# A change to a kernel

A Trainium2 kernel in raw Bass. Each change is traced through the code before it is run; then its result is given, and at the end why.

## The inputs

The reference program's inputs, by name, type and shape:

~~~text
L0_attn_x: float32 [1, 2048, 128]
L0_attn_w_qkv: float32 [128, 384]
L0_attn_w_o: float32 [128, 128]
L0_attn_log_scale: float32 [16]
L0_ffn_w1: float32 [512, 128]
L0_ffn_b1: float32 [512]
L0_ffn_w2: float32 [128, 512]
L0_ffn_b2: float32 [128]
L1_attn_W_q: float32 [128, 128]
L1_attn_W_k: float32 [128, 128]
L1_attn_W_v: float32 [128, 128]
L1_attn_W_o: float32 [128, 128]
L1_ffn_w_gate: int32 [384, 128]
L1_ffn_w_up: int32 [384, 128]
L1_ffn_w_down: int32 [128, 384]
~~~

## The kernel

This version passes the check below. Parts that the changes do not touch are left out, as marked.

~~~python
from contextlib import ExitStack
import numpy as np
import concourse.bass as bass
from concourse import mybir
FP32, BF16, I32 = mybir.dt.float32, mybir.dt.bfloat16, mybir.dt.int32
ALU = mybir.AluOpType
ACT = mybir.ActivationFunctionType
AX = mybir.AxisListType
P = 128
T, D = 2048, 128
H, DH = 16, 8
NT = T // P
BLK = 512
TPB = BLK // P
NB = T // BLK
TPU = 2
NU = NT // TPU
HG = 4
NG = H // HG
ROWS = 64
MROW = 48
VW = 32
HID0, HID1 = 512, 384
C0, C1 = HID0 // P, HID1 // P
EPS = 1e-5
SCALE = float(DH) ** -0.5
NEG = -1e30
FIRST = [sum(TPB * (q + 1) for q in range(b)) for b in range(NB + 1)]
STEPS = FIRST[NB]
LEAD = 20
HEAD = STEPS - LEAD
LAG = 2
NSLOT = 16
S_BANKS, E_BANKS, O_BANK, X_BANK = 0, 4, 6, 7
AT_BANKS, WO_BANKS = (0, 1, 2, 4), (3, 3, 3, 5)
TURNING = (4, 5, 7)
def block_of(step):
    return max(b for b in range(NB) if FIRST[b] <= step)
def rope_frequencies():
    gamma = np.asarray((14.134725142, 21.022039639, 25.01085758, 30.424876126), np.float32)
    inv0 = np.float32(1.0) / (gamma / gamma[0])
    inv1 = np.float32(10000.0) ** (np.float32(-2.0) * np.arange(DH // 2, dtype=np.float32) / np.float32(DH))
    return [float(v) for v in inv0], [float(v) for v in inv1.astype(np.float32)]
def wait(eng, sem, value):
    eng.wait_ge(sem, value)
    eng.sem_inc(wait.passed, 1)
class Chain:
    def __init__(self, eng, sem):
        self.eng, self.sem, self.n = eng, sem, 0
    def __call__(self, ins):
        self.n += 1
        ins.then_inc(self.sem, 1)
        self.eng.wait_ge(self.sem, self.n)
    def mark(self, ins):
        self.n += 1
        ins.then_inc(self.sem, 1)
        return self.n
def build(nc, x_in, w_qkv, w_o0, log_scale, w1, b1, w2, b2, w_q, w_k, w_v, w_o1, w_gate, w_up, w_down, out):
    ctx = ExitStack()
    with ctx:
        def sb(name, shape, dt):
            return ctx.enter_context(nc.sbuf_tensor(name, shape, dt))
        def sem(name):
            return ctx.enter_context(nc.semaphore(name))
        X = sb("x_res", [P, NT, D], FP32)
        XN = sb("x_norm", [P, NT, D], FP32)
        ATT = XN
        VX = sb("v_all", [P, NT, H, DH + 1], FP32)
        QKA = sb("q_and_k_all", [P, 2, H // 2, T], BF16)
        QA, KA = QKA[:, 0], QKA[:, 1]
# ... lines 71 to 73 left out
        VG = sb("v_group", [P, NT, HG, VW], FP32)
        WORK = sb("work", [P, 11264], FP32)
        SIN = sb("sin", [P, 2, NT, H * DH // 2], FP32)
        COS = sb("cos", [P, 2, NT, H * DH // 2], FP32)
        WQKV = sb("w_qkv_sb", [P, 2, 3 * D], FP32)
        WO = sb("w_o_sb", [P, 2, D], FP32)
        W1T = sb("w1_t", [P, HID0], FP32)
        W2T = sb("w2_t", [P, C0, D], FP32)
        WGT = sb("w_gate_t", [P, HID1], FP32)
        WUT = sb("w_up_t", [P, HID1], FP32)
        WDT = sb("w_down_t", [P, C1, D], FP32)
        B1 = sb("b1_sb", [P, C0], FP32)
        B2 = sb("b2_sb", [P, D], FP32)
        IDF = sb("ident_f", [P, P], FP32)
        IDB = sb("ident_b", [P, P], BF16)
        CM = sb("causal_b", [P, P], BF16)
        STAT = sb("ln_stat", [P, NT, 6], FP32)
        MV = sb("ln_mv", [P, NT, 2], FP32)
        VAR = sb("ln_var", [P, NT], FP32)
        ROOT = sb("ln_root", [P, NT], FP32)
        RSTD = sb("ln_rstd", [P, NT], FP32)
        MX = sb("max_parts", [P, NB, TPB, HG], FP32)
        NM = sb("neg_max", [P, TPB * HG], FP32)
        NR = sb("neg_max_rest", [P, 2, TPB * HG], FP32)
        MP = sb("neg_max_bf", [P, TPB, HG, 3], BF16)
        MT = sb("neg_max_rows", [HG * 3, 2, BLK], BF16)
        RD = sb("o_recip", [P, TPB, HG], FP32)
        PS = ctx.enter_context(nc.psum_tensor("ps", [P, 8, 512], FP32))
        def bank(n):
            return PS[:, n, :]
        def bank_bf(n):
            return PS[:, n, :].bitcast(BF16)
        def work(at, n):
            return WORK[:, at:at + n]
        PR = WORK[:, 0:NSLOT * BLK].rearrange("p (s n) -> p s n", s=NSLOT)
        OT = work(NSLOT * BLK, BLK)
# ... lines 110 to 113 left out
        wait.passed = sem("waits_passed")
# ... lines 115 to 122 left out
        POSI = sb("positions_i", [P, NT], I32)
        POSF = sb("positions_f", [P, NT], FP32)
        TH0 = sb("angles_unscaled", [P, NT, DH // 2], FP32)
        ESC = sb("exp_log_scale", [P, H], FP32)
        AL = sb("mean_abs", [P, 2, C0], FP32)
        SG1, SG2 = SIN[:, 1].rearrange("p i m -> p (i m)")[:, 0:512], COS[:, 1].rearrange("p i m -> p (i m)")[:, 0:512]
        WI = [w.rearrange("p (c n) -> p c n", c=C1) for w in (WGT[:, :], WUT[:, :])] + [WDT[:, :, :]]
        TURNED = [[WQKV[:, 1, n * P:(n + 1) * P] for n in range(3)] + [WO[:, 1, :]],
# ... lines 131 to 147 left out
        def load_biases(act):
            act.dma_start(ESC[:, :], log_scale.rearrange("(a n) -> a n", a=1).broadcast_to([P, H])).then_inc(ld_b, 16)
            act.wait_ge(ld_b, 16)
            act.activation(ESC[:, :], ESC[:, :], ACT.Exp).then_inc(scale_ready, 1)
            act.dma_start(B1[:, :], b1.rearrange("(c p) -> p c", p=P), allow_slow_non_contiguous=True).then_inc(ld_b, 16)
            act.dma_start(B2[:, :], b2.rearrange("(a n) -> a n", a=1).broadcast_to([P, D])).then_inc(ld_b, 16)
        def constants(pool):
            pool.iota(POSI[:, :], pattern=[[P, NT]], base=0, channel_multiplier=1).then_inc(pool_chain, 1)
            for m in (IDF, IDB, CM):
                pool.memset(m[:, :], 0.0).then_inc(pool_chain, 1)
            pool.wait_ge(pool_chain, 4)
            for m in (IDF, IDB):
                pool.affine_select(out=m[:, :], in_=m[:, :], compare_op=ALU.not_equal, fill=1.0,
                                   base=0, pattern=[[-1, P]], channel_multiplier=1).then_inc(ident_ready, 1)
            pool.affine_select(out=CM[:, :], in_=CM[:, :], compare_op=ALU.is_ge, fill=NEG,
                               base=0, pattern=[[-1, P]], channel_multiplier=1).then_inc(ident_ready, 1)
        def angles(eng, link, layer):
# ... lines 165 to 173 left out
            if layer == 0:
                eng.wait_ge(scale_ready, 1)
                e = ESC[:, :].unsqueeze(1).unsqueeze(3).broadcast_to([P, NT, H, DH // 2])
                link(eng.tensor_tensor(th4, t0, e, ALU.mult))
            else:
                link(eng.tensor_copy(th4, t0))
            magic = 1.5 * 2.0 ** 23
            link(eng.tensor_scalar(k, th, float(1 / (2 * np.pi)), magic, ALU.mult, ALU.add))
            eng.tensor_scalar(k, k, magic, None, ALU.subtract).then_inc(turns_ready, 1)
        def reduce_angles(dve, link, layer):
            th, k = (v[:, layer].rearrange("p i m -> p (i m)") for v in (SIN, COS))
            dve.wait_ge(turns_ready, layer + 1)
            c1 = 6.28125
            c2 = float(np.float32(np.round((2 * np.pi - c1) * 2 ** 21) / 2 ** 21))
            c3 = float(np.float32(2 * np.pi - c1 - c2))
            for c in (c1, c2, c3):
                link(dve.scalar_tensor_tensor(out=th, in0=k, scalar=-c, in1=th, op0=ALU.mult, op1=ALU.add))
            dve.tensor_scalar(th, th, 3.1415925, -3.1415925, ALU.min, ALU.max).then_inc(theta_ready, 1)
        def sines(act, layer):
            th, k = (v[:, layer].rearrange("p i m -> p (i m)") for v in (SIN, COS))
            act.wait_ge(theta_ready, layer + 1)
            act.activation(k, th, ACT.Sin, scale=0.5).then_inc(sin_ready, 1)
            act.activation(th, th, ACT.Sin).then_inc(sin_ready, 1)
        def cosines(eng, link, layer):
            k = COS[:, layer].rearrange("p i m -> p (i m)")
            eng.wait_ge(sin_ready, 2 * layer + 2)
            link(eng.tensor_tensor(k, k, k, ALU.mult))
            eng.tensor_scalar(k, k, -2.0, 1.0, ALU.mult, ALU.add).then_inc(tables, 1)
        def prepare_weights(dve, link):
# ... lines 203 to 205 left out
            for n, (s, red) in enumerate(((W1T[:, :].rearrange("p (c n) -> p c n", c=C0), P),
# ... lines 207 to 210 left out
                g2 = SG2.rearrange("p (c n) -> p c n", c=c)
                link(dve.tensor_reduce(al, s, AX.X, ALU.add, apply_absolute_value=True))
                link(dve.tensor_scalar(al, al, 1.0 / red, None, ALU.mult))
                link(dve.tensor_scalar(g1, s, 0.0, None, ALU.is_gt))
# ... lines 215 to 220 left out
        def turn_weights(pe, n):
            pe.wait_ge(ld_w, 16 * 10)
            if n >= 1:
                pe.wait_ge(raw_ready, 1)
            if n >= 4:
                pe.wait_ge(w_kept, n - 3)
            for c, src in enumerate(TURNED[n]):
                last = pe.transpose(PS[:, n % 4, c * P:(c + 1) * P], src, IDF[:, :])
            last.then_inc(w_turned, 1)
        def keep_weights(dve, n):
            dve.wait_ge(w_turned, n + 1)
            if n == 0:
                dve.tensor_copy(WQKV[:, 1, :], PS[:, 0, 0:3 * D])
                dve.tensor_copy(WO[:, 1, :], PS[:, 0, 3 * D:4 * D]).then_inc(w_kept, 1)
            else:
                dst = (W1T[:, :], W2T[:, :, :].rearrange("p c n -> p (c n)"), WGT[:, :], WUT[:, :],
                       WDT[:, :, :].rearrange("p c n -> p (c n)"))[n - 1]
                dve.tensor_copy(dst, PS[:, n % 4, 0:dst.shape[1]]).then_inc(w_kept, 1)
        def row_statistics(dve, link, blocks, var_ready, loaded=None):
            ts = slice(TPB * blocks[0], TPB * (blocks[-1] + 1))
            for b in blocks:
                if loaded:
                    dve.wait_ge(loaded[b], 16)
                for i in range(TPB * b, TPB * (b + 1)):
                    n = link.mark(dve.bn_stats(STAT[:, i, :], X[:, i, :]))
            dve.wait_ge(link.sem, n)
            for i in range(ts.start, ts.stop):
                m = link.mark(dve.bn_aggr(MV[:, i, :], STAT[:, i, :]))
            dve.wait_ge(link.sem, m)
            dve.tensor_scalar(VAR[:, ts], MV[:, ts, 1], EPS, None, ALU.add).then_inc(var_ready, 1)
        def root(act, n, blocks, var_ready, root_ready):
            ts = slice(TPB * blocks[0], TPB * (blocks[-1] + 1))
            act.wait_ge(var_ready, n)
            act.activation(ROOT[:, ts], VAR[:, ts], ACT.Sqrt).then_inc(root_ready, 1)
        def invert_roots(dve, link, n, blocks, root_ready):
            ts = slice(TPB * blocks[0], TPB * (blocks[-1] + 1))
            dve.wait_ge(root_ready, n)
            link(dve.reciprocal(RSTD[:, ts], ROOT[:, ts]))
            link(dve.tensor_tensor(ROOT[:, ts], RSTD[:, ts], RSTD[:, ts], ALU.mult))
            link(dve.tensor_tensor(ROOT[:, ts], ROOT[:, ts], VAR[:, ts], ALU.mult))
            link(dve.tensor_scalar(ROOT[:, ts], ROOT[:, ts], -0.5, 1.5, ALU.mult, ALU.add))
            link(dve.tensor_tensor(RSTD[:, ts], RSTD[:, ts], ROOT[:, ts], ALU.mult))
        def normalise_rows(dve, b):
            for i in range(TPB * b, TPB * (b + 1)):
                last = dve.tensor_scalar(XN[:, i, :], X[:, i, :], MV[:, i, 0:1], RSTD[:, i:i + 1],
                                         ALU.subtract, ALU.mult)
            return last
        def attention(layer):
            L = f"l{layer}_"
            p1_loaded = [sem(f"{L}max_operands{b}") for b in range(NB)]
            p2_loaded = [sem(f"{L}operands{b}") for b in range(NB)]
            m_written = [sem(f"{L}max_rows{b}") for b in range(NB)]
            v_loaded = sem(L + "v_group")
            s_full, s_read = sem(L + "scores_full"), sem(L + "scores_read")
            nm_ready, nm_chain, mp_ready = sem(L + "neg_max"), sem(L + "split_chain"), sem(L + "max_split")
            m_turned, m_kept = sem(L + "max_turned"), sem(L + "max_kept")
            e_full, e_done, masked = sem(L + "exp_in"), sem(L + "exp_done"), sem(L + "masked")
            pv_done, o_kept, o_turned = sem(L + "pv_done"), sem(L + "o_kept"), sem(L + "o_turned")
            recip, o_ready, normed = sem(L + "recip"), normalised[layer], att_normed[layer]
            turned, kept = sem(L + "xn_turned"), sem(L + "xn_kept")
            qkv_ready, qk_kept, v_kept = sem(L + "qkv_ready"), sem(L + "qk_kept"), sem(L + "v_kept")
            chain, rotated, rest1, rest2 = sem(L + "op_chain"), sem(L + "rotated"), sem(L + "rest1"), sem(L + "rest2")
            high, mid, low, doubled = sem(L + "high"), sem(L + "mid"), sem(L + "low"), sem(L + "doubled")
            edge, stacked, stored = sem(L + "edge"), sem(L + "stacked"), sem(L + "stacks_stored")
            QK = work(0, NU * 512).rearrange("p (u t a n) -> p u t a n", u=NU, t=TPU, a=2)
            ROT = [work(4096 + 512 * n, 512) for n in range(2)]
            tmp = [work(5120 + 256 * n, 256).rearrange("p (a t m) -> p t a m", t=TPU, a=2) for n in range(4)]
            R1, R2 = work(6144, 512), work(6656, 512)
            ASM = [work(7168 + 2048 * n, 2048).bitcast(BF16).rearrange("p (a t h c) -> p a t h c", t=TPU, a=2, h=H)
                   for n in range(2)]
            XNV = VG[:, :, :, :].rearrange("p i j c -> p (i j c)")
            def rows_of(v):
                return v.rearrange("p (r d) -> p r d", d=DH)
            def asm_rows(u, n):
                return ASM[u % 2].rearrange("p a t h c -> p (a t h) c")[:, :, DH * n:DH * (n + 1)]
            def part(u, a, n):
                return ASM[u % 2][:, a].rearrange("p t h c -> p (t h) c")[:, :, DH * n:DH * (n + 1)]
            def words(u, a):
                return ASM[u % 2][:, a].rearrange("p t h c -> p (t h) c").bitcast(I32)\
                    .rearrange("p r (n w) -> p r n w", w=DH // 2)
            BESIDE = {2: range(0, 1), 3: range(1, 3), 4: range(3, 4), 5: range(4, 6), 6: range(6, 8), 7: range(8, 12)}
            BEHIND = range(12, LEAD)
            M_END = {FIRST[b + 1] - 1: b for b in range(NB)}
            PREPARE = 22
            TURN_WEIGHTS = {23: (0,), 28: (1, 2, 3), 29: (4, 5)}
            TURN_ATT, PROJECT_ATT = {31: 0, 33: 1, 35: 2}, {32: 0, 34: 1, 36: 2}
            M_TURN, O_TURN, O_KEEP = 2, 4, 2
            def max_step(t):
                b = block_of(t)
                c, q = divmod(t - FIRST[b], TPB)
                return b, c, q, (BLK if c < b else P * (q + 1))
            def exp_step(s):
                b = block_of(s)
                kt = s - FIRST[b]
                return b, kt, P * max(0, kt - TPB * b)
            def beside(g, s, nxt):
                return (g, s + LEAD) if s < HEAD else (nxt, s - HEAD) if nxt is not None else None
            def maxima_ended(g, s, nxt, ago):
                t = s + LEAD - ago
                who, t = (g, t) if t < STEPS else (nxt, t - STEPS)
                return (who, M_END[t]) if t in M_END and who is not None else None
            def block_ended(g, s, prev, ago):
                t = s - ago
                who, t = (g, t) if t >= 0 else (prev, t + STEPS)
                return (who, M_END[t]) if t in M_END and who is not None else None
            def drive(eng, step):
                for s in range(HEAD):
                    step(0, s, None, None)
                with eng.Fori(0, NG - 1) as g:
                    for s in range(HEAD, STEPS):
                        step(g, s, None, g + 1)
                    for s in range(HEAD):
                        step(g + 1, s, g, None)
                for s in range(HEAD, STEPS):
                    step(NG - 1, s, None, None)
            def wait_for(eng, sem, value):
                if not (isinstance(value, int) and value <= 0):
                    if eng.engine in (mybir.EngineType.Pool, mybir.EngineType.SP):
                        wait(eng, sem, value)
                    else:
                        eng.wait_ge(sem, value)
            USES = []
            for s in range(STEPS):
                USES += [(s, "exp", j) for j in range(HG)]
                USES += [(s, "max", M_END[e]) for e in M_END if (e - LEAD + M_TURN - s) % STEPS == 0]
                USES += [(s, "out", M_END[e]) for e in M_END if (e + O_TURN - s) % STEPS == 0]
            assert len(USES) % len(TURNING) == 0
            def turning_bank(s, kind, n):
                return TURNING[USES.index((s % STEPS, kind, n)) % len(TURNING)]
            def max_bank(g, b):
                at = FIRST[b + 1] - 1 - LEAD + M_TURN
                return X_BANK if isinstance(g, int) and g == 0 and at < 0 else turning_bank(at, "max", b)
            def out_bank(b):
                return turning_bank(FIRST[b + 1] - 1 + O_TURN, "out", b)
            def bank_free(g, s, kind, n, prev):
                at = USES.index((s, kind, n)) - len(TURNING)
                while True:
                    if at < 0 and prev is None:
                        return e_done, 0
                    s, kind, n = USES[at % len(USES)]
                    before = 0 if at >= 0 else -1
                    if kind == "exp":
                        return e_done, g * (4 * STEPS) + (before * 4 * STEPS + 4 * s + n + 1)
                    if kind == "max":
                        ahead = 1 if s >= HEAD + M_TURN else 0
                        if not (isinstance(g, int) and g + before + ahead == NG):
                            return m_kept, g * NB + ((before + ahead) * NB + n + 1)
                    if kind == "out":
                        behind = 1 if s < O_TURN else 0
                        if not (isinstance(g, int) and g + before - behind < 0):
                            return o_ready, g * NB + ((before - behind) * NB + n + 1)
                    at -= len(TURNING)
            def sync(sp):
                if layer == 0:
                    load_inputs(sp)
                def load_max(g, b):
                    cols = slice(BLK * b, BLK * (b + 1))
                    for j in range(HG):
                        rows = slice(ROWS * (j % 2), ROWS * (j % 2) + 32)
                        sp.dma_start(QK1[32 * j:32 * j + 32, :, cols],
                                     QKA[rows, :, bass.ds(g * 2 + j // 2, 1), cols].squeeze(2)).then_inc(p1_loaded[b], 16)
                def load_exp(g, b):
                    cols = slice(BLK * b, BLK * (b + 1))
                    for j in range(2):
                        rows = slice(ROWS * j, ROWS * (j + 1))
                        sp.dma_start(K2[rows, j:HG:2, cols], KA[rows, bass.ds(g * 2, 2), cols]).then_inc(p2_loaded[b], 16)
                    sp.dma_start(Q2[:, :, cols], QA[:, bass.ds(g * 2, 2), cols]).then_inc(p2_loaded[b], 16)
                def write_max(g, b):
                    wait_for(sp, m_kept, g * NB + (b + 1))
                    wait_for(sp, p2_loaded[b], g * 48 + 48)
                    for j in range(HG):
                        at = ROWS * (j % 2) + MROW
                        sp.dma_start(Q2[at:at + 3, j // 2, BLK * b:BLK * (b + 1)], MT[3 * j:3 * j + 3, b % 2, :])\
                          .then_inc(m_written[b], 16)
                for b in range(NB):
                    sp.wait_ge(stored, 8 * (b + 1))
                    load_max(0, b)
                    if b == NB - 1:
                        write_max(0, 0)
                    sp.wait_ge(zeroed, 1)
                    load_exp(0, b)
                write_max(0, 1)
                with sp.Fori(0, NG - 1) as g:
                    write_max(g, 2)
                    for b in range(NB):
                        wait_for(sp, s_full, g * (2 * STEPS) + 2 * (FIRST[NB - 1] + TPB * (b + 1)))
                        load_max(g + 1, b)
                    write_max(g, 3)
                    for b in range(NB):
                        wait_for(sp, e_full, g * (4 * STEPS) + 4 * (FIRST[NB - 1] + TPB * (b + 1)))
                        load_exp(g + 1, b)
                        if b < 2:
                            write_max(g + 1, b)
                write_max(NG - 1, 2)
                write_max(NG - 1, 3)
                for b in range(NB):
                    sp.wait_ge(p1_loaded[b], 64 * NG)
                    sp.wait_ge(p2_loaded[b], 48 * NG)
                    sp.wait_ge(m_written[b], 64 * NG)
            def tensor(pe):
                def maxima(g, t, pairs=(0, 1)):
                    b, c, q, w = max_step(t)
                    if t == FIRST[b] and 0 in pairs:
                        wait_for(pe, p1_loaded[b], g * 64 + 64)
                    at = P * (TPB * b + q)
                    for pair in pairs:
                        wait_for(pe, s_read, g * (2 * STEPS) + (2 * t + pair - 1))
                        for j in (2 * pair, 2 * pair + 1):
                            rows = slice(32 * j, 32 * j + 32)
                            last = pe.matmul(PS[:, S_BANKS + j, 0:w], QK1[rows, 0, at:at + P],
                                             QK1[rows, 1, BLK * c:BLK * c + w], start=True, stop=(c < b))
                        if c == b:
                            for j in (2 * pair, 2 * pair + 1):
                                last = pe.matmul(PS[:, S_BANKS + j, w - P:w], IDB[:, :], CM[:, :],
                                                 start=False, stop=True)
                        last.then_inc(s_full, 1)
                def turn_max(g, b, at=None):
                    wait_for(pe, mp_ready, g * NB + (b + 1))
                    if at is None:
                        wait_for(pe, m_kept, b)
                    else:
                        wait_for(pe, *bank_free(*at))
                    for q in range(TPB):
                        last = pe.transpose(bank_bf(max_bank(g, b))[0:3 * HG, q * P:(q + 1) * P],
                                            MP[:, q, :, :].rearrange("p j n -> p (j n)"), IDB[:, :])
                    last.then_inc(m_turned, 1)
                def scores(g, s, j, prev):
                    b, kt, q0 = exp_step(s)
                    if kt == 0 and j == 0:
                        wait_for(pe, p2_loaded[b], g * 48 + 48)
                        wait_for(pe, m_written[b], g * 64 + 64)
                    wait_for(pe, *bank_free(g, s, "exp", j, prev))
                    pe.matmul(PS[:, turning_bank(s, "exp", j), 0:BLK - q0], K2[:, j, kt * P:(kt + 1) * P],
                              Q2[:, j // 2, BLK * b + q0:BLK * (b + 1)], start=True, stop=True).then_inc(e_full, 1)
                def product(g, s):
                    b, kt, q0 = exp_step(s)
                    if kt == 0:
                        wait_for(pe, o_kept, g * NB + b)
                        wait_for(pe, v_loaded, g * NB + (b + 1))
                    wait_for(pe, e_done, g * (4 * STEPS) + 4 * (s + 1))
                    if kt >= TPB * b:
                        wait_for(pe, masked, g * NT + (kt + 1))
                    for j in range(HG):
                        last = pe.matmul(PS[VW * j:VW * (j + 1), O_BANK, q0:BLK], VG[:, kt, j, :],
                                         PR[:, (4 * s + j) % NSLOT, 0:BLK - q0],
                                         start=(kt == 0), stop=(kt == TPB * (b + 1) - 1))
                    last.then_inc(pv_done, 1)
                def turn_output(g, b, at=None):
                    wait_for(pe, o_kept, g * NB + (b + 1))
                    if at is not None:
                        wait_for(pe, *bank_free(*at))
                    for q in range(TPB):
                        last = pe.transpose(PS[:, out_bank(b), q * P:(q + 1) * P], OT[:, q * P:(q + 1) * P], IDF[:, :])
                    last.then_inc(o_turned, 1)
                def lead(g, t):
                    maxima(g, t)
                    if t - M_TURN in M_END:
                        turn_max(g, M_END[t - M_TURN])
                def step(g, s, prev, nxt):
                    at = beside(g, s, nxt)
                    scores(g, s, 0, prev)
                    if at:
                        maxima(*at, (0,))
                    scores(g, s, 1, prev)
                    if s >= LAG:
                        product(g, s - LAG)
                    elif prev is not None:
                        product(prev, STEPS + s - LAG)
                    scores(g, s, 2, prev)
                    if at:
                        maxima(*at, (1,))
                    scores(g, s, 3, prev)
                    if who := maxima_ended(g, s, nxt, M_TURN):
                        turn_max(*who, (g, s, "max", who[1], prev))
                    if who := block_ended(g, s, prev, O_TURN):
                        turn_output(*who, (g, s, "out", who[1], prev))
                    if isinstance(g, int) and g == NG - 1 and s >= HEAD:
                        if s == PREPARE:
                            pe.wait_ge(s_read, NG * 2 * STEPS)
                        if layer == 0:
                            for n in TURN_WEIGHTS.get(s, ()):
                                turn_weights(pe, n)
                        if s in TURN_ATT:
                            pe.wait_ge(w_kept, len(TURNED))
                            turn_attention(pe, layer, TURN_ATT[s])
                        if s in PROJECT_ATT:
                            project_attention(pe, layer, PROJECT_ATT[s])
                def turn(b):
                    pe.wait_ge(normed, b + 1)
                    if b >= 2:
                        pe.wait_ge(kept, b - 1)
                    for t in range(TPB):
                        last = pe.transpose(PS[:, O_BANK + b % 2, t * P:(t + 1) * P], XN[:, TPB * b + t, :], IDF[:, :])
                    last.then_inc(turned, 1)
                def project(u):
                    pe.wait_ge(kept, u // 2 + 1)
                    if u >= 2:
                        pe.wait_ge(v_kept, u - 1)
                    for t in range(TPU):
                        at = P * (TPU * u + t)
                        last = pe.matmul(PS[:, TPU * (u % 2) + t, 0:3 * D], XNV[:, at:at + P], WQKV[:, layer, :],
                                         start=True, stop=True)
                    last.then_inc(qkv_ready, 1)
                def stack(u):
                    pe.wait_ge(low, u + 1)
                    pe.wait_ge(doubled, u + 1)
                    pe.wait_ge(edge, min(4, 3 + u))
                    for f in range(4):
                        n = 4 * u + f
                        if n >= 3:
                            pe.wait_ge(stored, n - 2)
                        for k in range(4):
                            for t in range(TPU):
                                h = 8 * (f % 2) + 2 * k
                                last = pe.transpose(
                                    bank_bf(E_BANKS + n % 3)[:, (TPU * k + t) * P:(TPU * k + t + 1) * P],
                                    ASM[u % 2][:, f // 2, t, h:h + 2, :].rearrange("p h c -> p (h c)"), IDB[:, :])
                        last.then_inc(stacked, 1)
                pe.wait_ge(ident_ready, 3)
                turn(0)
                turn(1)
                pe.wait_ge(ld_qkv, 16)
                project(0)
                project(1)
                turn(2)
                project(2)
                project(3)
                turn(3)
                for u in range(NU):
                    if u == 0:
                        for n in range(4, NU):
                            project(n)
                    stack(u)
                    for t in BESIDE.get(u, ()):
                        lead(0, t)
                for t in BEHIND:
                    lead(0, t)
                pe.wait_ge(stored, 4 * NU)
                pe.wait_ge(m_kept, 2)
                drive(pe, step)
                for s in range(STEPS - LAG, STEPS):
                    product(NG - 1, s)
                pe.wait_ge(o_ready, NG * NB - 1)
                pe.wait_ge(m_kept, NG * NB)
                turn_output(NG - 1, NB - 1)
            def vector(dve):
                def reduce(g, t):
                    b, c, q, w = max_step(t)
                    if t == FIRST[b]:
                        wait_for(dve, nm_ready, g * NB + b)
                    for pair in range(2):
                        wait_for(dve, s_full, g * (2 * STEPS) + (2 * t + pair + 1))
                        dve.tensor_reduce(MX[:, c, q, 2 * pair:2 * pair + 2],
                                          PS[:, S_BANKS + 2 * pair:S_BANKS + 2 * pair + 2, 0:w], AX.X, ALU.max)\
                           .then_inc(s_read, 1)
                    if t in M_END:
                        wait_for(dve, s_read, g * (2 * STEPS) + 2 * (t + 1))
                        wait_for(dve, mp_ready, g * NB + b)
                        dve.tensor_reduce(NM[:, :], MX[:, 0:b + 1, :, :].rearrange("p c q j -> p (q j) c"),
                                          AX.X, ALU.max, negate=True).then_inc(nm_ready, 1)
                def keep_max(g, b):
                    wait_for(dve, m_turned, g * NB + (b + 1))
                    before = g * 64 + (64 if b >= 2 else 0)
                    wait_for(dve, m_written[(b - 2) % NB], before)
                    dve.tensor_copy(MT[:, b % 2, :], bank_bf(max_bank(g, b))[0:3 * HG, 0:BLK]).then_inc(m_kept, 1)
                def normalise(g, b):
                    wait_for(dve, o_turned, g * NB + (b + 1))
                    o = bank(out_bank(b)).rearrange("p (q j c) -> p q j c", q=TPB, j=HG)
                    dve.reciprocal(RD[:, :, :], o[:, :, :, DH]).then_inc(recip, 1)
                    wait_for(dve, recip, g * NB + (b + 1))
                    dst = ATT[:, TPB * b:TPB * (b + 1), bass.ds(g * (HG * DH), HG * DH)]
                    dve.tensor_tensor(dst.rearrange("p q (j d) -> p q j d", d=DH), o[:, :, :, 0:DH],
                                      RD[:, :, :].unsqueeze(3).broadcast_to([P, TPB, HG, DH]), ALU.mult)\
                       .then_inc(o_ready, 1)
                def lead(g, t):
                    reduce(g, t)
                    if t - M_TURN in M_END:
                        keep_max(g, M_END[t - M_TURN])
                def step(g, s, prev, nxt):
                    if at := beside(g, s, nxt):
                        reduce(*at)
                    if at := maxima_ended(g, s, nxt, M_TURN):
                        keep_max(*at)
                    if at := block_ended(g, s, prev, O_TURN):
                        normalise(*at)
                    if isinstance(g, int) and g == NG - 1 and s >= HEAD:
                        if layer == 0 and s == PREPARE:
                            prepare_weights(dve, Chain(dve, dve_chain))
                        if layer == 0 and s == max(TURN_WEIGHTS):
                            for n in range(len(TURNED)):
                                keep_weights(dve, n)
                        if s in PROJECT_ATT:
                            keep_attention(dve, layer, PROJECT_ATT[s])
                            add_attention(dve, link, layer, PROJECT_ATT[s])
                def rotate(u):
                    dve.wait_ge(qk_kept, u + 1)
                    x1, x2 = (QK[:, u].rearrange("p t a (m two) -> p t a m two", two=2)[:, :, :, :, n] for n in (0, 1))
                    y1, y2 = (ROT[u % 2].rearrange("p (a t m two) -> p t a m two", a=2, t=TPU, two=2)[:, :, :, :, n]
                              for n in (0, 1))
                    cos, sin = (v[:, layer, TPU * u:TPU * (u + 1), :].unsqueeze(2).broadcast_to([P, TPU, 2, D // 2])
                                for v in (COS, SIN))
                    if u >= 1:
                        dve.wait_ge(rotated, u)
                    dve.tensor_tensor(tmp[0], x1, cos, ALU.mult)
                    dve.tensor_tensor(tmp[1], x2, sin, ALU.mult)
                    dve.tensor_tensor(tmp[2], x1, sin, ALU.mult)
                    link(dve.tensor_tensor(tmp[3], x2, cos, ALU.mult))
                    dve.tensor_tensor(y1, tmp[0], tmp[1], ALU.subtract)
                    dve.tensor_tensor(y2, tmp[2], tmp[3], ALU.add).then_inc(rotated, 1)
                link = Chain(dve, chain)
                if layer == 0:
                    row_statistics(dve, link, range(NB), var_ready[0], ld_x)
                    invert_roots(dve, link, 1, range(NB), root_ready[0])
                    for b in range(NB):
                        normalise_rows(dve, b).then_inc(normed, 1)
                        if b == 0:
                            reduce_angles(dve, link, 0)
                else:
                    invert_roots(dve, link, 2, (NB - 1,), root_ready[2])
                    normalise_rows(dve, NB - 1).then_inc(normed, 1)
# ... lines 641 to 643 left out
                rotate(0)
                for u in range(NU):
                    dve.wait_ge(high, u + 1)
                    if u >= 1:
                        dve.wait_ge(rest2, u)
                    dve.tensor_tensor(rows_of(R1), rows_of(ROT[u % 2]), asm_rows(u, 0), ALU.subtract).then_inc(rest1, 1)
                    if u + 1 < NU:
                        rotate(u + 1)
                    dve.wait_ge(mid, u + 1)
# ... lines 653 to 655 left out
                    for t in BESIDE.get(u - 1, ()):
                        lead(0, t)
                for t in (*BESIDE[NU - 1], *BEHIND):
                    lead(0, t)
                drive(dve, step)
                normalise(NG - 1, NB - 1)
            def scalar(act):
                def keep_output(g, b):
                    wait_for(act, pv_done, g * STEPS + FIRST[b + 1])
                    wait_for(act, o_turned, g * NB + b)
                    act.activation(OT[:, :], bank(O_BANK), ACT.Copy).then_inc(o_kept, 1)
                def step(g, s, prev, nxt):
                    b, kt, q0 = exp_step(s)
                    wait_for(act, pv_done, g * STEPS + (s - NSLOT // HG + 1))
                    for j in range(HG):
                        e = 4 * s + j
                        wait_for(act, e_full, g * (4 * STEPS) + (e + 1))
                        act.activation(PR[:, e % NSLOT, 0:BLK - q0], PS[:, turning_bank(s, "exp", j), 0:BLK - q0],
                                       ACT.Exp, scale=SCALE).then_inc(e_done, 1)
                        if j == 1 and (at := block_ended(g, s, prev, O_KEEP)):
                            keep_output(*at)
                def keep_turned(b):
                    act.wait_ge(turned, b + 1)
                    act.activation(XNV[:, BLK * b:BLK * (b + 1)], bank(O_BANK + b % 2), ACT.Copy).then_inc(kept, 1)
                def keep_qkv(u):
                    act.wait_ge(qkv_ready, u + 1)
                    banks = slice(TPU * (u % 2), TPU * (u % 2) + TPU)
                    act.activation(QK[:, u].rearrange("p t a n -> p t (a n)"), PS[:, banks, 0:2 * D], ACT.Copy)\
                       .then_inc(qk_kept, 1)
                    act.activation(VX[:, TPU * u:TPU * (u + 1), :, 0:DH],
                                   PS[:, banks, 2 * D:3 * D].rearrange("p t (h d) -> p t h d", d=DH), ACT.Copy)\
                       .then_inc(v_kept, 1)
                def store(n):
                    u, f = divmod(n, 4)
                    act.wait_ge(stacked, n + 1)
                    dst = (QA, KA)[f // 2][:, 4 * (f % 2):4 * (f % 2) + 4, TPU * P * u:TPU * P * (u + 1)].bitcast(I32)
                    act.copy(dst, PS[:, E_BANKS + n % 3, :].bitcast(I32).rearrange("p (s n) -> p s n", s=4))\
                       .then_inc(stored, 1)
                def write_high(u):
                    act.wait_ge(rotated, u + 1)
                    if u >= 2:
                        act.wait_ge(stacked, 4 * (u - 1))
                    act.activation(asm_rows(u, 0), rows_of(ROT[u % 2]), ACT.Copy).then_inc(high, 1)
# ... lines 699 to 713 left out
                keep_turned(3)
                for u in range(NU):
                    if u >= 1:
                        store(4 * (u - 1))
                        store(4 * (u - 1) + 1)
                    if 2 * u + 5 < NU:
                        keep_qkv(2 * u + 4)
                    act.wait_ge(rest1, u + 1)
                    act.activation(asm_rows(u, 3), rows_of(R1), ACT.Copy).then_inc(mid, 1)
                    if u >= 1:
                        store(4 * (u - 1) + 2)
                        store(4 * (u - 1) + 3)
                    if 2 * u + 5 < NU:
                        keep_qkv(2 * u + 5)
                    if u + 1 < NU:
                        write_high(u + 1)
                    act.wait_ge(rest2, u + 1)
# ... lines 731 to 733 left out
                for f in range(4):
                    store(4 * (NU - 1) + f)
                drive(act, step)
                keep_output(NG - 1, NB - 1)
            def gpsimd(pool):
                def load_v(g, b):
                    tiles = slice(TPB * b, TPB * (b + 1))
                    pool.tensor_copy(VG[:, tiles, :, 0:DH + 1], VX[:, tiles, bass.ds(g * HG, HG), :]).then_inc(v_loaded, 1)
# ... lines 742 to 754 left out
                def lead(g, t):
                    if t in M_END:
                        split_max(g, M_END[t])
                def step(g, s, prev, nxt):
                    b, kt, q0 = exp_step(s)
                    n = s - LAG - 1 - FIRST[NB - 1]
                    if n > 0 and n % TPB == 0 and nxt is not None:
                        wait_for(pool, pv_done, g * STEPS + (s - LAG - 1))
                        load_v(nxt, n // TPB - 1)
                    if s == LAG and prev is not None:
                        wait_for(pool, pv_done, g * STEPS)
                        load_v(g, NB - 1)
                    if kt >= TPB * b:
                        wait_for(pool, e_done, g * (4 * STEPS) + 4 * (s + 1))
                        v = PR[:, 4 * s % NSLOT:4 * s % NSLOT + HG, 0:P]
                        pool.affine_select(out=v, in_=v, compare_op=ALU.is_ge, fill=0.0, base=0,
                                           pattern=[[0, HG], [1, P]], channel_multiplier=-1).then_inc(masked, 1)
                    if at := maxima_ended(g, s, nxt, 0):
                        split_max(*at)
# ... lines 774 to 789 left out
                if layer == 0:
                    pool.memset(K2[:, :, :].bitcast(I32), 0).then_inc(zeroed, 1)
                    pool.memset(VX[:, :, :, DH:DH + 1], 1.0).then_inc(zeroed, 1)
                for u in range(NU):
                    pool.wait_ge(high, u + 1)
                    for a, to in ((0, slice(1, 5, 3)), (1, slice(2, 6, 3))):
# ... lines 796 to 802 left out
                    for t in BESIDE.get(u - 1, ()):
                        lead(0, t)
                pool.wait_ge(v_kept, NU)
                pool.wait_ge(qkv_ready, NU)
                pool.memset(VG[:, :, :, :], 0.0).then_inc(zeroed, 1)
                pool.wait_ge(zeroed, 3 + layer)
                for b in range(NB):
                    load_v(0, b)
                for t in (*BESIDE[NU - 1], *BEHIND):
                    lead(0, t)
                drive(pool, step)
            return sync, tensor, vector, scalar, gpsimd
        AT = work(8704, T)
        def turn_attention(pe, layer, b):
            pe.wait_ge(normalised[layer], (NG - 1) * NB + b + 1)
            for t in range(TPB):
                last = pe.transpose(PS[:, AT_BANKS[b], t * P:(t + 1) * P], ATT[:, TPB * b + t, :], IDF[:, :])
            last.then_inc(a_turned[layer], 1)
        def keep_attention(dve, layer, b):
            dve.wait_ge(a_turned[layer], b + 1)
            dve.tensor_copy(AT[:, BLK * b:BLK * (b + 1)], bank(AT_BANKS[b])).then_inc(a_kept[layer], 1)
        def project_attention(pe, layer, b):
            pe.wait_ge(a_kept[layer], b + 1)
            if 1 <= b < NB - 1:
                pe.wait_ge(added[layer], b)
            for t in range(TPB):
                at = P * (TPB * b + t)
                last = pe.matmul(PS[:, WO_BANKS[b], t * P:(t + 1) * P], AT[:, at:at + P], WO[:, layer, :],
                                 start=True, stop=True)
            last.then_inc(projected[layer], 1)
        def add_attention(dve, link, layer, b):
            dve.wait_ge(projected[layer], b + 1)
            x = X[:, TPB * b:TPB * (b + 1), :].rearrange("p t d -> p (t d)")
            dve.tensor_tensor(x, x, bank(WO_BANKS[b]), ALU.add).then_inc(added[layer], 1)
            dve.wait_ge(added[layer], b + 1)
            row_statistics(dve, link, (b,), var_ready[2 * layer + 1])
        def feed_forward(layer):
            L = f"l{layer}_"
            normed, turned, kept = sem(L + "ff_normed"), sem(L + "ff_turned"), sem(L + "ff_kept")
            hid_full, hid_done, gate_done = sem(L + "hid_full"), sem(L + "hid_done"), sem(L + "gate_done")
            down, chain, stored = sem(L + "down"), sem(L + "ff_chain"), sem(L + "stored")
            x_done = sem(L + "x_done")
            ln = 2 * layer + 1
            nh = (C0, C1)[layer]
            XNT = VG[:, :, :, :].rearrange("p i j c -> p (i j c)")
            HT = [work(2048 + 512 * n, 512) for n in range(2 * nh)]
            GT = [work(6144 + 512 * n, 512) for n in range(2)]
            def tensor(pe):
                def turn(b):
                    pe.wait_ge(normed, b + 1)
                    if b >= 2:
                        pe.wait_ge(kept, b - 1)
                    for t in range(TPB):
                        last = pe.transpose(PS[:, O_BANK + b % 2, t * P:(t + 1) * P], XN[:, TPB * b + t, :], IDF[:, :])
                    last.then_inc(turned, 1)
                def up(b):
                    pe.wait_ge(kept, b + 1)
                    if b == 0:
                        pe.wait_ge(added[layer], NB - 1)
                    xs = XNT[:, BLK * b:BLK * (b + 1)]
                    for c in range(nh):
                        for k, w in enumerate((W1T,) if layer == 0 else (WGT, WUT)):
                            n = ((1, 2)[layer]) * (nh * b + c) + k
                            if n >= 4:
                                pe.wait_ge(hid_done if layer == 0 or k else gate_done,
                                           n - 3 if layer == 0 else (n - 4) // 2 + 1)
                            pe.matmul(bank(n % 4), w[:, c * P:(c + 1) * P], xs, start=True, stop=True).then_inc(hid_full, 1)
                def back(b):
                    pe.wait_ge(hid_done, nh * (b + 1))
                    pe.wait_ge(added[layer], NB)
                    if b >= 2:
                        pe.wait_ge(x_done, b - 1)
                    w = (W2T, WDT)[layer]
                    for t in range(TPB):
                        for c in range(nh):
                            last = pe.matmul(PS[:, E_BANKS + b % 2, t * P:(t + 1) * P],
                                             HT[nh * (b % 2) + c][:, t * P:(t + 1) * P], w[:, c, :],
                                             start=(c == 0), stop=(c == nh - 1))
                    last.then_inc(down, 1)
# ... lines 882 to 891 left out
            def scalar(act):
                root(act, NB - 1, range(NB - 1), var_ready[ln], root_ready[ln])
                for b in range(NB):
                    act.wait_ge(turned, b + 1)
                    act.activation(XNT[:, BLK * b:BLK * (b + 1)], bank(O_BANK + b % 2), ACT.Copy).then_inc(kept, 1)
                    if b == 0:
                        root(act, NB, (NB - 1,), var_ready[ln], root_ready[ln])
                        if layer == 0:
                            act.wait_ge(ld_b, 48)
                    for c in range(nh):
                        n = nh * b + c
                        if layer == 0:
# ... lines 904 to 906 left out
                            act.activation(HT[nh * (b % 2) + c], bank(n % 4), ACT.Gelu, bias=B1[:, c:c + 1])\
                               .then_inc(hid_done, 1)
                        else:
                            act.wait_ge(hid_full, 2 * n + 1)
                            if n >= 2:
# ... lines 912 to 916 left out
            def vector(dve):
                link = Chain(dve, chain)
                def add(b):
                    dve.wait_ge(down, b + 1)
                    x = X[:, TPB * b:TPB * (b + 1), :]
                    o = bank(E_BANKS + b % 2).rearrange("p (t d) -> p t d", t=TPB)
                    if layer == 0:
                        tmp = XN[:, TPB * b:TPB * (b + 1), :]
                        link(dve.tensor_tensor(tmp, o, B2[:, :].unsqueeze(1).broadcast_to([P, TPB, D]), ALU.add))
                        dve.tensor_tensor(x, x, tmp, ALU.add).then_inc(x_done, 1)
                        dve.wait_ge(x_done, b + 1)
                        row_statistics(dve, link, (b,), var_ready[2])
                    else:
                        dve.tensor_tensor(x, x, o, ALU.add).then_inc(x_done, 1)
                invert_roots(dve, link, 1, range(NB - 1), root_ready[ln])
# ... lines 932 to 941 left out
                for b in range(NB):
                    if layer == 1:
# ... lines 944 to 951 left out
                        if b >= 1:
                            add(b - 1)
                    else:
                        if b == NB - 1:
                            invert_roots(dve, link, 1, range(NB - 1), root_ready[2])
# ... lines 957 to 961 left out
            def sync(sp):
                if layer == 1:
                    for b in range(NB):
                        sp.wait_ge(x_done, b + 1)
                        sp.dma_start(out[0, BLK * b:BLK * (b + 1), :].rearrange("(i p) d -> p i d", p=P),
                                     X[:, TPB * b:TPB * (b + 1), :]).then_inc(stored, 16)
                    sp.wait_ge(stored, 16 * NB)
            return sync, tensor, vector, scalar
        att0, ff0, att1, ff1 = attention(0), feed_forward(0), attention(1), feed_forward(1)
        with nc.Block() as block:
            @block.sync
            def _(sp):
                att0[0](sp)
                att1[0](sp)
                ff1[0](sp)
            @block.tensor
            def _(pe):
                for part in (att0, ff0, att1, ff1):
                    part[1](pe)
            @block.vector
            def _(dve):
                for part in (att0, ff0, att1, ff1):
                    part[2](dve)
            @block.scalar
            def _(act):
                for part in (att0, ff0, att1, ff1):
                    part[3](act)
            @block.gpsimd
            def _(pool):
                att0[4](pool)
                att1[4](pool)
_INS = ['L0_attn_x', 'L0_attn_w_qkv', 'L0_attn_w_o', 'L0_attn_log_scale', 'L0_ffn_w1', 'L0_ffn_b1', 'L0_ffn_w2',
        'L0_ffn_b2', 'L1_attn_W_q', 'L1_attn_W_k', 'L1_attn_W_v', 'L1_attn_W_o', 'L1_ffn_w_gate', 'L1_ffn_w_up',
        'L1_ffn_w_down']
def kernel(**inputs):
# ... lines 997 to 1002 left out
    for name in _INS:
        a = _np.ascontiguousarray(inputs[name])
        arrays[f"in_{name}"] = a
        args.append(nc.dram_tensor(f"in_{name}", a.shape, _mybir.dt.from_np(a.dtype), kind="ExternalInput").ap())
    args.append(nc.dram_tensor("out_x", (1, T, D), _mybir.dt.float32, kind="ExternalOutput").ap())
# ... lines 1008 to 1011 left out
~~~

## The check

Each version is built for the chip and then run in the instruction-level simulator with its race detector on. The run must end, and the outputs must be finite and agree with the reference within bounds. A version can fail by a data race, a semaphore race, a deadlock, NaN or inf, wrong values, a read of memory that it has not written, or a refusal by the build. The simulator fills memory that was never written with NaN and refuses most reads of bytes that still belong to an earlier tile.

## Change 1, to the kernel above

~~~diff
--- before.py
+++ after.py
@@ -300,6 +300,7 @@
                     .rearrange("p r (n w) -> p r n w", w=DH // 2)
             BESIDE = {2: range(0, 1), 3: range(1, 3), 4: range(3, 4), 5: range(4, 6), 6: range(6, 8), 7: range(8, 12)}
             BEHIND = range(12, LEAD)
+            WARM, WARM0 = 3, 0
             M_END = {FIRST[b + 1] - 1: b for b in range(NB)}
             PREPARE = 22
             TURN_WEIGHTS = {23: (0,), 28: (1, 2, 3), 29: (4, 5)}
@@ -472,8 +473,14 @@
                     for q in range(TPB):
                         last = pe.transpose(PS[:, out_bank(b), q * P:(q + 1) * P], OT[:, q * P:(q + 1) * P], IDF[:, :])
                     last.then_inc(o_turned, 1)
+                def stay_warm(n):
+                    for _ in range(n):
+                        pe.matmul(PS[:, O_BANK, 0:P], IDB[:, :], CM[:, :], start=True, stop=True)
                 def lead(g, t):
-                    maxima(g, t)
+                    maxima(g, t, (0,))
+                    stay_warm(WARM if t >= 12 else WARM0)
+                    maxima(g, t, (1,))
+                    stay_warm(WARM if t >= 12 else WARM0)
                     if t - M_TURN in M_END:
                         turn_max(g, M_END[t - M_TURN])
                 def step(g, s, prev, nxt):
@@ -553,6 +560,7 @@
                     stack(u)
                     for t in BESIDE.get(u, ()):
                         lead(0, t)
+                pe.wait_ge(stored, 4 * NU)
                 for t in BEHIND:
                     lead(0, t)
                 pe.wait_ge(stored, 4 * NU)
~~~

### Trace

1. Hunks in order.
 - Hunk 1 adds the Python constants `WARM, WARM0 = 3, 0`.
 - Hunk 2 adds `stay_warm(n)`: n matmuls into `PS[:, O_BANK, 0:P]` (bank 6, columns 0..127) from `IDB` and `CM`, with no semaphore. The PE `lead` now calls `maxima` once per pair, with `stay_warm` after each call.
 - Hunk 3 adds `pe.wait_ge(stored, 4 * NU)`, that is 32, before the `BEHIND` loop. The same wait after the loop stays.

2. Where `stay_warm` emits anything. `WARM if t >= 12 else WARM0` gives 0 for t = 0..11, which are the BESIDE trips. `BEHIND = range(12, LEAD)` gives t = 12..19, with 3 + 3 matmuls each, so 48 per layer. `drive` uses `step`, which calls `maxima` directly, so nothing is emitted inside the Fori.

3. Does the split of `maxima` change a wait or a count? At t = 12 (FIRST[2] = 12), `if t == FIRST[b] and 0 in pairs` waits on `p1_loaded[2]` >= 64 in the first call only. The second call follows it on the same queue. Pair 0 waits `s_read` >= 2t - 1 = 23 and pair 1 waits 24; at t = 19 the values are 37 and 38. These equal the old values. `s_full` rises once per pair, so DVE still sees 2t+1 and 2t+2.

4. Are the operands legal and written? `IDB` and `CM` are [128,128] bf16 in SBUF, and the output is fp32, 512 bytes within one bank. Pool builds both with memset and affine_select, and PE passes `pe.wait_ge(ident_ready, 3)` before any turn. The product holds 0 or -1e30, both finite. `maxima` already multiplies the same pair of tensors.

5. Is bank 6 still in use by another engine at t = 12? `stack` writes `E_BANKS + n % 3`, so n = 2, 5, ..., 29 land in bank 6, and ACT reads it in `store(n)`. Store 29 is the last such read. Each store increments `stored` on the copy itself, 32 in all, and ACT is FIFO. The new wait for 32 precedes the first warm matmul, so that read is complete. Without hunk 3 the warm matmuls could meet store 29; hunk 3 orders them.

6. Other bank 6 users. `keep_turned(0)` and `keep_turned(2)` read bank 6 and increment `kept`; `project(7)` waits `kept` >= 4, long before. `max_bank(0, b)`: b = 1 has at = 11 - 20 + 2 < 0, so `turn_max` at t = 13 uses bank 7. DVE reduces banks 0..3. The `TURNING` banks are 4, 5 and 7. In layer 1 the same printed PE lines hold, with a fresh `stored` semaphore.

7. Can the new wait close a cycle? PE stands at 32 after `stack(7)` and leads 8..11.
 - ACT needs `stacked` 29..32, all issued by `stack(7)`, plus `rest1` and `rest2` from DVE up to u = 7.
 - DVE inside its u loop runs leads only for `BESIDE.get(u - 1)`, at most t = 7, whose matmuls PE issued after `stack(6)`. DVE's leads 8..19 come after the loop.
 - PE's leads 8..11 need `s_read` from DVE's leads 8..11, which need PE matmuls already issued. DVE's lead at t = 8 itself needs nothing from t >= 12.
 - Lines 731 to 733 of `scalar` and 653 to 655 of `vector` are left out. The printed ACT code has no lead work and reaches `store(28..31)` without any maximum of t >= 12.
 SP waits on `stored` 24 and 32 and is only served by ACT. No cycle shows.

8. Does t = 13 deadlock? `turn_max(0, 1)` waits `mp_ready` >= 2, produced by Pool after its lead at t = 11. That Pool lead follows `v_kept`, `qkv_ready` and the load_v copies, none of which wait on PE's BEHIND. The body of `split_max` is left out, but its place in the order is untouched.

9. Does junk in bank 6 reach the attention output? The first `product(0, 0)` has kt = 0 and q0 = 0, with start=True on each of the four 32-partition quadrants. Each clears the quadrant's bits over the bank and overwrites columns 0..511. kt = 1 then accumulates from column 128 onto fresh data. The Trainium skill (PSUM page) gives `first_mm` exactly that zero region, and its TensorE page says matmuls complete in program order. The warm matmuls are therefore finished before the product, whose `e_done` wait also follows a later PE matmul. ACT first reads bank 6 in `keep_output`, after `pv_done` >= 4.

10. Is there a row-tile clash? `maxima` uses K = 32 row tiles into banks 0..3, while warm matmuls use all rows into bank 6. The banks differ. Three warm matmuls in a row share one tile shape and bank, in order.

11. Weighing. No fault was met. The riskiest new access is the first warm write to bank 6 against `store(29)`, and it is closed by the added `pe.wait_ge(stored, 4 * NU)`. The remaining doubt is the omitted ACT lines. The forecast is a pass.

Verdict before the run: it passes the check (chance of passing: 93 in 100).

### Result

The version passed the check.

## Why change 1 passed

A near version failed with a data race:

~~~text
PsumBankConflict: PSUM bank conflict (core 0): PE WRITE(ps) and the earlier Activation READ(ps) both use PSUM bank 6, partitions 0-31, and nothing orders them: the earlier instruction is Activation instruction #89 and engine PE is only synchronized with Activation instructions through #88.
Prior Instruction I-8889 : ACT TensorCopy wait:S[l0_stacked]>=30 out=[dt.int32@q_and_k_all_set+4992:[[16384, 128], [1024, 4], [1, 128]]] in=[dt.int32@ps_set+3072:[[4096, 128], [1, 512]]]  update:S[l0_stacks_stored]++1
[cut]
~~~

From that version to this one:

~~~diff
--- before.py
+++ after.py
@@ -561,4 +561,5 @@
                     for t in BESIDE.get(u, ()):
                         lead(0, t)
+                pe.wait_ge(stored, 4 * NU)
                 for t in BEHIND:
                     lead(0, t)
~~~

`stack(u)` writes `bank_bf(E_BANKS + n % 3)`, and ACT reads it back in `store(n)`. With n = 29 that is bank 6, which is `O_BANK`, the bank that `stay_warm` now writes at t = 12 to 19.

The last store wait inside `stack(7)` is `pe.wait_ge(stored, n - 2)` with n = 31, so `stored` >= 29. That covers store(0) to store(28) and leaves store(29) open. The leads of `BESIDE[7]` are not warm and add no `stored` wait. The added `pe.wait_ge(stored, 4 * NU)` raises the count to 32 before the first warm matmul. The increments sit on ACT's own reads, so all those reads have ended.

The near version lacks only that line. Its message names an ACT read waiting `l0_stacked` >= 30, which is store(29), at input offset 3072 = 6 * 512, with PE synchronized just one ACT instruction short of it. The rule comes from the message and from the PSUM page: two engines on one bank and quadrant must be ordered.

In the kernel before the change, the same leads wrote banks 0 to 3 and, in `turn_max`, bank 7, and the later wait for 32 came before PE wrote bank 6 again. The junk left behind is overwritten by `start=(kt == 0)` over columns 0 to 511. The early wait closes no cycle in the printed lines.

On a chip. No chip run of this version is shown, and a pass in the simulator leaves that open.

The trace in hindsight. The forecast was right. Step 5 decided it, and the near run bears it out. Step 7 is false in two places. "PE's leads 8..11 need `s_read` from DVE's leads 8..11": the waits run from 15 to 22, which DVE's leads 7 to 10 supply. "SP waits on `stored` 24 and 32 and is only served by ACT": the waits are 8, 16, 24 and 32, and SP also waits on `zeroed` from Pool before `load_exp`, and on `m_kept` in `write_max`. Neither error opens a cycle. Step 7 rested partly on left-out ACT and DVE lines, and step 8 on the unseen body of `split_max`; the pass settles both doubts about deadlock in the simulator.

To carry over. When filler matmuls are added to a prologue, find the last reader of their PSUM bank and check that the semaphore count already waited for covers that very read; a lagged wait such as `n - 2` leaves the last reads uncovered.
